# A change to a kernel

A Trainium2 kernel in raw Bass. Each change is traced through the code before it is run; then its result is given, and at the end why.

## The inputs

From the reference program:

~~~python
kernel_name = 'mk_gps_d4_gnn_r16_3df359'
~~~

The reference program's inputs, by name, type and shape:

~~~text
x: float32 [512, 768]
src: int32 [16384]
dst: int32 [16384]
L0_gnn_W1: float32 [768, 6144]
L0_gnn_a_src1: float32 [8, 768]
L0_gnn_a_dst1: float32 [8, 768]
L0_gnn_b1: float32 [6144]
L0_gnn_W2: float32 [6144, 768]
L0_gnn_a_src2: float32 [1, 768]
L0_gnn_a_dst2: float32 [1, 768]
L0_gnn_b2: float32 [768]
L0_mix_ln1_g: float32 [768]
L0_mix_ln1_b: float32 [768]
L0_mix_qkv_w: float32 [768, 2304]
L0_mix_qkv_b: float32 [2304]
L0_mix_w_orf: float32 [12, 64, 384]
L0_mix_proj_w: float32 [768, 768]
L0_mix_proj_b: float32 [768]
L0_mix_ln2_g: float32 [768]
L0_mix_ln2_b: float32 [768]
L0_mix_fc1_w: float32 [768, 3072]
L0_mix_fc1_b: float32 [3072]
L0_mix_fc2_w: float32 [3072, 768]
L0_mix_fc2_b: float32 [768]
L0_ffn_input_ids: int32 [1, 128]
L0_ffn_gate_w: float32 [768, 8]
L0_ffn_gate_bias: float32 [8]
L0_ffn_w1: float32 [8, 768, 192]
L0_ffn_w2: float32 [8, 192, 768]
L0_ffn_w3: float32 [8, 768, 192]
L0_ffn_w1s: float32 [768, 192]
L0_ffn_w2s: float32 [192, 768]
L0_ffn_w3s: float32 [768, 192]
L1_gnn_W1: float32 [768, 768]
L1_gnn_a_src1: float32 [8, 96]
L1_gnn_a_dst1: float32 [8, 96]
L1_gnn_b1: float32 [768]
L1_gnn_W2: float32 [768, 768]
L1_gnn_a_src2: float32 [1, 768]
L1_gnn_a_dst2: float32 [1, 768]
L1_gnn_b2: float32 [768]
L1_mix_ln_gamma: float32 [768]
L1_mix_ln_beta: float32 [768]
L1_mix_w_qkv: float32 [2304, 768]
L1_mix_w_proj: float32 [768, 768]
L1_mix_b_proj: float32 [768]
L1_ffn_fc1_w: float32 [192, 768]
L1_ffn_fc1_b: float32 [192]
L1_ffn_fc2_w: float32 [768, 192]
L1_ffn_fc2_b: float32 [768]
L1_ffn_gate_pair: float32 [6, 2, 768]
L1_ffn_atom_in_w: float32 [5, 192, 768]
L1_ffn_atom_in_b: float32 [5, 192]
L1_ffn_atom_out_w: float32 [5, 768, 192]
L1_ffn_atom_out_b: float32 [5, 768]
L1_ffn_balance_bias: float32 [6, 2]
L2_gnn_W: float32 [768, 768]
L2_gnn_b: float32 [768]
L2_mix_Wq: float32 [768, 768]
L2_mix_bq: float32 [768]
L2_mix_Wk: float32 [768, 768]
L2_mix_bk: float32 [768]
L2_mix_Wv: float32 [768, 768]
L2_mix_bv: float32 [768]
L2_mix_Wo: float32 [768, 768]
L2_mix_bo: float32 [768]
L2_ffn_shared_gate: float32 [768, 1536]
L2_ffn_shared_up: float32 [768, 1536]
L2_ffn_shared_down: float32 [1536, 768]
L2_ffn_routed_gate: float32 [3, 768, 1536]
L2_ffn_routed_up: float32 [3, 768, 1536]
L2_ffn_routed_down: float32 [3, 1536, 768]
L2_ffn_router_w: float32 [768, 3]
L2_ffn_routing_bias: float32 [3]
L3_gnn_W: float32 [768, 768]
L3_gnn_b: float32 [768]
L3_mix_qkv_w: float32 [768, 2304]
L3_mix_qkv_b: float32 [2304]
L3_mix_proj_w: float32 [768, 768]
L3_mix_proj_b: float32 [768]
L3_mix_fc1_w: float32 [768, 3072]
L3_mix_fc1_b: float32 [3072]
L3_mix_fc2_w: float32 [3072, 768]
L3_mix_fc2_b: float32 [768]
L3_mix_ln1_w: float32 [768]
L3_mix_ln1_b: float32 [768]
L3_mix_ln2_w: float32 [768]
L3_mix_ln2_b: float32 [768]
L3_ffn_router_w: float32 [768, 8]
L3_ffn_w1: float32 [8, 768, 192]
L3_ffn_b1: float32 [8, 192]
L3_ffn_w2: float32 [8, 192, 768]
L3_ffn_b2: float32 [8, 768]
~~~

## The kernel

This version passes the check below. Parts that the changes do not touch are left out, as marked.

~~~python
from contextlib import ExitStack, contextmanager
import concourse.bass as bass
import numpy as np
from concourse import mybir
F32 = mybir.dt.float32
F32R = mybir.dt.float32r
BF16 = mybir.dt.bfloat16
I32 = mybir.dt.int32
I16 = mybir.dt.int16
ALU = mybir.AluOpType
ACT = mybir.ActivationFunctionType
AX_X = mybir.AxisListType.X
P = 128
N = 512
D = 768
KC = D // P
NT = N // P
# ... lines 18 to 22 left out
GAT = 8
# ... lines 24 to 49 left out
class Side:
# ... lines 51 to 63 left out
    def loop(self, what, n):
        key = f"{what}/{self.name}"
        self.per = self.events.get(key, {})
        before, held = dict(self.seen), dict(self.pending)
# ... lines 68 to 107 left out
    "mlp3/act": {"tile_for_act": 6, "act_own": 6},
# ... lines 109 to 120 left out
def build(nc, t, out, only=None, LOOP_EVENTS={}):
# ... lines 122 to 130 left out
    with ctx:
# ... lines 132 to 141 left out
        aux = sb("aux", [P, 4, N])
        with ExitStack() as s:
            A, B, H = ((sb(f"{n}_hi", [P, KC, N], F32R, s), sb(f"{n}_lo", [P, KC, N], F32R, s)) for n in "ABH")
        exp_02, head_f, exp_1 = ((sb(f"{n}_0", [P, KC, N]), sb(f"{n}_1", [P, KC, N])) for n in ("exp_02", "head_f", "exp_1"))
# ... lines 146 to 152 left out
        row = sb("row", [P, N])
# ... lines 154 to 162 left out
        ident = sb("ident", [P, P])
        ones = sb("ones", [P, P])
        ones_r = sb("ones_r", [P, P], F32R)
        ones_b = sb("ones_b", [P, 2], BF16)
        nv = sb("nv", [P, 16, NT])
        al = sb("al", [P, 2, NT, GAT])
        gat_v = sb("gat_v", [P, 4, NT, GAT])
# ... lines 170 to 174 left out
        with ExitStack() as s:
            edge_w = [sb(f"edge_w{u}", [P, NT, N], F32, s) for u in range(2)]
# ... lines 177 to 211 left out
        ps = ctx.enter_context(nc.psum_tensor("ps", [P, 8, N], F32))
        scr_n = scr[:, :, :].rearrange("p k n -> p (k n)").rearrange("p (m d) -> p m d", m=NT)
        hidden = exp_1[0]
        counts_f = exp_02[0]
        spread = w1_ring[:, :, :].rearrange("p a d -> p (a d)")[:, 0:NT * N].rearrange("p (m n) -> p m n", m=NT)
# ... lines 217 to 223 stand in the diff
        def w1_slot(n):
            return w1_ring[:, n] if n < 4 else w1_last[:, :]
        W1_RING, W1_EARLY = 5, 4
# ... lines 227 to 244 left out
        w_high, w_split, w_used = sem("w_high"), sem("w_split"), sem("w_used")
# ... lines 246 to 258 left out
        logits_out, row_terms, row_sets = sem("logits_out"), sem("row_terms"), sem("row_sets")
        exps_merged, inv_made = sem("exps_merged"), sem("inv_made")
# ... lines 261 to 263 left out
        def _(sp):
# ... lines 265 to 270 left out
            for n, (first, count, whole, before) in enumerate(stretches):
# ... lines 272 to 275 left out
                freed, freed_turns = raw_used if whole else w_split, before + count
                with sp.Fori(1, count) as i:
                    for b in range(6):
                        sp.wait_ge(freed, i * 6 + (before * 6 + b - 5))
                        load(i + first, b)
        @block.gpsimd
        def _(pool):
            pool.memset(ident[:, :], 0.0).then_inc(pool_done, 1)
            pool.wait_ge(pool_done, 1)
            pool.affine_select(out=ident[:, :], in_=ident[:, :], compare_op=ALU.not_equal, fill=1.0, base=0,
# ... lines 286 to 289 left out
            pool.memset(ones_b[:, :], 1.0).then_inc(setup_done, 1)
            pool.memset(nv[:, :, :], 0.0).then_inc(setup_done, 1)
            def split(turn, n, b):
                pool.wait_ge(raw_in[b], turn * 16 + 16)
                if n > 0:
                    pool.wait_ge(w_used, n * 6 + (b - 5))
# ... lines 296 to 307 left out
        def _(pe):
            S = Side(pe, "pe", None, LOOP_EVENTS)
            S.pending = {}
            def use(b):
                if S.pending.get(b):
                    reader = S.pending.pop(b)
                    pe.wait_ge(bank_free[reader][b], S.due(bank_free[reader][b]))
            def done(mm, b, reader):
                mm.then_inc(tile_for[reader], 1)
                S.pending[b] = reader
            def blocks(n=1):
                pe.wait_ge(w_split, S.due(w_split, n))
            owed = [0]
            def blocks_used(n=1, last=True):
                if not last:
                    owed[0] += n
                    return
                pe.matmul(ps[0:2, 7, 0:2], ones_b[:, :], ones_b[:, :], start=True, stop=True,
                          skip_group_check=True).then_inc(w_used, n)
# ... lines 327 to 329 left out
            def whole_block_used(last=False):
                raw_owed[0] += 1
                if last:
                    raw_given_back(pe.matmul(ps[0:2, 7, 0:2], ones_b[:, :], ones_b[:, :], start=True, stop=True,
                                             skip_group_check=True))
# ... lines 335 to 340 left out
            def mm3(o, wh, wl, xh, xl, first, last):
                mm = pe.matmul(o, wh, xh, start=first, stop=False, skip_group_check=True)
                if owed[0]:
                    mm.then_inc(w_used, owed[0])
# ... lines 345 to 347 left out
            def tile_t(b, g, j, X, reader, chunks=range(KC), c0=0, c1=N, since=None, mid=None):
                use(b)
                for n, k in enumerate(chunks):
                    if since:
                        pe.wait_ge(dve_to_pe, since[k])
# ... lines 353 to 359 left out
            def turn_t(X, reader, since=None, last=True, staged=False, after=None, behind_chunk=None, halfway=None):
                if since:
                    blocks(3)
                    if staged:
                        pe.wait_ge(dve_to_pe, since[2])
                    for j in range(3):
                        use(j)
                    for k in range(KC):
                        pe.wait_ge(dve_to_pe, since[k])
                        for j in range(3):
                            mm = mm3(ps[:, j], w_hi[:, 0, j, k], w_lo[:, 0, j, k], X[0][:, k], X[1][:, k], k == 0, k == KC - 1)
                            if k == KC - 1:
                                done(mm, j, reader)
                        if behind_chunk:
                            behind_chunk(k)
                    blocks_used(3, False)
                    if after:
                        after(2)
                for g in range(1 if since else 0, 2):
                    for j in range(3):
                        blocks()
                        tile_t(3 * g + j, g, j, X, reader, mid=(lambda: halfway(3 * g + j)) if halfway else None)
                        blocks_used(1, last and g == 1 and j == 2)
                        if after:
                            after(3 * g + j)
            def turn_n(X, reader, mid=None, since=None, last=True):
                if since:
# ... lines 387 to 389 left out
                    for k in range(KC):
                        pe.wait_ge(dve_to_pe, since[k])
# ... lines 392 to 424 left out
            def norm(since=None):
                use(6)
                for j in range(KC):
                    if since:
                        pe.wait_ge(dve_to_pe, since[j])
                    elif j in S.pending:
                        pe.wait_ge(bank_free["dve"][j], S.seen.get(bank_free["dve"][j].name, 0) + 1)
                    mm = pe.matmul(ps[:, 6], ones[:, :], norm_src[0][:, j], start=j == 0, stop=j == KC - 1,
                                   skip_group_check=True)
                done(mm, 6, "dve")
                use(7)
                for j in range(KC):
                    pe.wait_ge(act_to_pe, S.due(act_to_pe))
                    mm = pe.matmul(ps[:, 7], ones[:, :], aux[:, j % 4], start=j == 0, stop=j == KC - 1,
                                   skip_group_check=True)
# ... lines 440 to 477 left out
            def gat_den():
                use(6)
                for m in range(NT):
                    pe.wait_ge(dve_to_pe, S.due(dve_to_pe))
                    pe.matmul(ps[:, 6], ones_r[:, :], e_hi[:, m], start=m == 0, stop=False, skip_group_check=True)
                    mm = pe.matmul(ps[:, 6], ones_r[:, :], e_lo[:, m], start=False, stop=m == NT - 1,
                                   skip_group_check=True)
# ... lines 485 to 501 left out
            def x_to_nodes(units):
                for u in units:
                    half, w = divmod(u, KC)
# ... lines 505 to 510 left out
            def head_den():
                use(7)
                for m in range(NT):
                    pe.wait_ge(e_split, S.due(e_split))
                    pe.matmul(ps[:, 7], ones_r[:, :], e_hi[:, m], start=m == 0, stop=False, skip_group_check=True)
                    mm = pe.matmul(ps[:, 7], ones_r[:, :], e_lo[:, m], start=False, stop=m == NT - 1,
                                   skip_group_check=True)
# ... lines 518 to 576 left out
            def linear_attention(X, what):
                with S.loop(what, 3) as i:
# ... lines 579 to 597 left out
                    for g in range(2):
                        pe.wait_ge(dve_to_pe, S.due(dve_to_pe))
                        use(6 + g)
                        for m in range(NT):
                            mm = pe.matmul(ps[:, 6 + g, 0:P + 2], k_n[:, g, m], v_n[:, g, m], start=m == 0, stop=m == NT - 1,
                                           skip_group_check=True)
# ... lines 604 to 613 left out
            def performer(X):
# ... lines 615 to 647 left out
                def keys_values(c, h):
                    use(6)
                    for r in range(3):
                        for m in range(NT):
                            mm = pe.matmul(ps[:, 6, r * 68:r * 68 + 66], k_feat[:, m, r * P:r * P + P],
                                           v_at(c // 3, m)[:, 2 * (c % 3) + h], start=m == 0, stop=m == NT - 1,
                                           skip_group_check=True)
# ... lines 655 to 701 left out
            def combine_rows():
                pe.wait_ge(dve_to_pe, S.due(dve_to_pe))
                use(6)
                for m in range(NT):
                    mm = pe.transpose(ps[0:16, 6, m * P:m * P + P], comb_n[:, m], ident[:, :])
                done(mm, 6, "dve")
            def experts(X, what, n, per_chunk):
                def expert(first):
                    turn_t(X, "act", normed, last=False)
                    if first:
                        combine_rows()
                    pe.wait_ge(dve_to_pe, S.due(dve_to_pe))
                    if not per_chunk:
                        use(6)
                        done(pe.matmul(ps[:, 6], sel_now[:, 0:P], comb_t[:, :], start=True, stop=True), 6, "dve")
                    for g in range(2):
                        for j in range(3):
                            blocks()
                            f = 3 * g + j
                            tile_t(f, g, j, X, "dve")
                            if per_chunk:
                                use(6)
                                done(pe.matmul(ps[:, 6], sel_now[:, f * P:f * P + P], comb_t[:, :], start=True, stop=True),
                                     6, "dve")
                            blocks_used(1, False)
                    turn_t(H, "dve", chunks_due())
                expert(True)
                with S.loop(what, n - 1):
                    expert(False)
            def transposes(src, reader, dst_tile_free=True):
                for j in range(KC):
                    use(j)
                    for m in range(NT):
                        mm = pe.transpose(ps[:, j, m * P:m * P + P], src(m, j), ident[:, :])
                    done(mm, j, reader)
            def degrees():
                pe.wait_ge(dve_to_pe, S.due(dve_to_pe))
                use(0)
                for m in range(NT):
                    mm = pe.matmul(ps[:, 0], ones[:, :], counts_f[:, m], start=m == 0, stop=m == NT - 1, skip_group_check=True)
                done(mm, 0, "dve")
            def to_nodes(src):
                for g in range(2):
                    for m in range(NT):
                        b = (4 * g + m) % 6
                        use(b)
                        for c in range(3):
                            mm = pe.transpose(ps[:, b, c * P:c * P + P], src[:, 3 * g + c, m * P:m * P + P], ident[:, :])
# ... lines 750 to 752 left out
            for e in range(EC):
                pe.wait_ge(hot_made, e + 1)
                for m in range(NT):
                    mm = pe.matmul(ps[:, m], hot[:, e % 4, 0, m * P:m * P + P], hot[:, e % 4, 1, :], start=e == 0,
                                   stop=e == EC - 1, skip_group_check=True)
# ... lines 758 to 762 left out
            for m in range(NT):
                use(4 + m % 2)
                for k in range(NT):
                    mm = pe.transpose(ps[:, 4 + m % 2, k * P:k * P + P], aux[:, k, m * P:m * P + P], ident[:, :])
# ... lines 767 to 770 left out
            def gat_logits():
                pe.wait_ge(u_split, S.due(u_split))
                use(6)
                for k in range(KC):
                    pe.wait_ge(dve_to_pe, plain[k])
# ... lines 776 to 788 stand in the diff
                pe.wait_ge(row_terms, half + 1)
# ... lines 790 to 805 stand in the diff
                    blocks(3)
                    for m in range(NT):
                        t = 4 * g + m
                        b = (0, 1, 4, 5)[t % 4]
                        use(b)
                        c = slice(m * P, m * P + P)
                        for k in range(KC):
                            mm = mm3(ps[:, b, 0:384].rearrange("p (j c) -> p j c", j=3), A[0][:, k, c], A[1][:, k, c],
                                     w_hi[:, g, :, k], w_lo[:, g, :, k], k == 0, k == KC - 1)
                        done(mm, b, "act")
                        between(t)
                    blocks_used(3, False)
            def gat_product(h):
                b = h % 2
                use(b)
                for k in range(NT):
                    pe.wait_ge(dve_to_pe, S.due(dve_to_pe))
                for m in range(NT):
                    for k in range(NT):
                        mm = pe.matmul(ps[:, b, m * P:m * P + C2], e_one[h % 4](k)[:, m * P:m * P + P],
                                       head_n[k // 2][:, k % 2, h], start=k == 0, stop=k == NT - 1, skip_group_check=True)
# ... lines 827 to 830 left out
            def norm_of(src, since=None):
                norm_src[0] = src
                norm(since)
            ran = lambda p: p in parts
            if part("mix0"):
                turn_t(H, "dve", performer(B))
                norm_of(acc)
                for i in range(3):
                    turn_t(B, "act", None if i else normed, last=False)
                    for j in range(KC):
                        S.pending.pop(j)
                    turn_t(H, "dve", chunks_due(), staged=True)
                turn_t(B, "act", last=False, after=lambda f: attention_terms() if f == 3 else
# ... lines 844 to 846 left out
                turn_t(H, "dve", chunks_due(), last=False, staged=True,
                       after=lambda f: x_to_nodes(range(4 * f - 12, 4 * f - 8)) if f >= 3 else None,
                       behind_chunk=lambda k: head_rows() if k == 0 else None)
# ... lines 850 to 854 left out
                for h in range(GAT):
# ... lines 856 to 861 left out
                    if h + 1 < GAT:
                        turn_n(H, "dve", last=False)
# ... lines 864 to 869 left out
            if part("ffn0"):
                norm_of(x)
                router_t(A, R0, 8)
                experts(A, "experts0", 2, True)
                for j in range(2):
                    blocks()
                    tile_t(j, 0, j, A, "act")
                    blocks_used(1, False)
                pe.wait_ge(dve_to_pe, S.due(dve_to_pe))
                for j in range(2):
# ... lines 880 to 883 left out
                    blocks_used(1, False)
                blocks(2)
                for f in range(KC):
                    use(f)
                    for c in range(2):
# ... lines 889 to 891 left out
                        mm = mm3(ps[:, f], w[0], w[1], H[0][:, c], H[1][:, c], c == 0, c == 1)
                    done(mm, f, "dve")
                blocks_used(2)
            norm_src[0] = x
            plain = norm_twice()
# ... lines 897 to 920 stand in the diff
                    if h + 4 < GAT:
                        gat_head_rows(h + 4)
                unpend()
# ... lines 924 to 926 left out
                turn_n(H, "act", since=chunks_due())
# ... lines 928 to 931 left out
            if part("ffn1"):
# ... lines 933 to 935 left out
                for k in range(KC):
                    mm = pe.matmul(ps[:, 6, 0:30], ones[:, :], aux[:, k % 4, (k // 4) * 32:(k // 4) * 32 + 30],
                                   start=k == 0, stop=k == KC - 1, skip_group_check=True)
                done(mm, 6, "dve")
                turn = first_turn("ffn1")
                for n in range(2):
                    for f in range(KC):
# ... lines 943 to 946 left out
                        for k in range(KC):
                            if q == 0:
                                pe.wait_ge(dve_to_pe, normed[k])
                            mm = pe.matmul(ps[:, f, c], raw[:, f // 3, f % 3, k], acc[:, k, c], start=k == 0,
                                           stop=k == KC - 1, skip_group_check=True)
# ... lines 952 to 957 left out
                for n in range(2):
                    for f in range(KC):
                        whole_block(turn + 2 + n, f)
                        if n == 0:
                            use(f)
                            for k in range(2):
                                if f == 0:
                                    pe.wait_ge(act_to_pe, S.due(act_to_pe))
                                mm = pe.matmul(ps[:, f], raw[:, f // 3, f % 3, k], scr[:, k], start=k == 0, stop=k == 1,
                                               skip_group_check=True)
# ... lines 968 to 973 left out
                        for k in range(2, KC) if n == 0 else range(KC):
                            mm = pe.matmul(o, raw[:, f // 3, f % 3, k], scr[:, 3, (6 * n + k) * 8 - 16:(6 * n + k) * 8 - 8],
                                           start=k == (2 if n == 0 else 0), stop=k == KC - 1, skip_group_check=True)
# ... lines 977 to 979 left out
                for f in range(KC):
                    mm = pe.matmul(ps[:, 6, 96 + f * 8:104 + f * 8], atom_b[:, f * P:f * P + P], cls_w[:, :], start=True,
                                   stop=True, skip_group_check=True)
# ... lines 983 to 985 left out
            if part("gnn2"):
                turn_n(A, "act", since=normed)
                graph_t("dve", True)
            if part("mix2"):
                turn_t(H, "dve", linear_attention(A, "attention2"))
# ... lines 991 to 1004 left out
            if part("ffn3"):
# ... lines 1006 to 1041 left out
                for n in range(3):
                    if n == 0:
                        pe.wait_ge(act_to_pe, S.due(act_to_pe))
                    for f in range(KC):
                        whole_block(turn + 3 + n, f)
                        use(f)
                        for e in range(3 * n, min(3 * n + 3, 8)):
                            for h in range(2):
                                k, q = 2 * (e - 3 * n) + h, 2 * e + h
                                mm = pe.matmul(ps[:, f, e * 64:e * 64 + 64], raw[:, f // 3, f % 3, k],
                                               hidden[:, q // 8, q % 8 * 64:q % 8 * 64 + 64], start=h == 0, stop=h == 1,
                                               skip_group_check=True)
# ... lines 1054 to 1068 left out
        def _(act):
# ... lines 1070 to 1072 left out
            def freed(ins, b):
                ins.then_inc(bank_free["act"][b], 1)
                act.wait_ge(bank_free["act"][b], S.due(bank_free["act"][b]))
# ... lines 1076 to 1091 left out
            def norm(src, dst, X, beta=None):
# ... lines 1093 to 1098 left out
                act.activation(row[:, :], row[:, :], ACT.Sqrt).then_inc(act_to_dve, 1)
                if X:
                    for j in range(KC):
                        act.wait_ge(dve_to_act, S.due(dve_to_act))
                        bias = {"bias": col(beta, j)} if beta else {}
                        act.activation(X[0][:, j], dst[:, j], ACT.Identity, **bias).then_inc(act_to_dve, 1)
            def norm_twice(beta):
# ... lines 1106 to 1113 left out
                act.activation(row[:, :], row[:, :], ACT.Sqrt).then_inc(act_to_dve, 1)
                for j in range(KC):
                    act.wait_ge(dve_to_act, S.due(dve_to_act))
                    act.activation(B[0][:, j], acc[:, j], ACT.Identity, bias=col(beta, j)).then_inc(act_to_dve, 1)
# ... lines 1118 to 1130 left out
            def edge_weights():
                act.wait_ge(tile_for["act"], S.due(tile_for["act"], 2))
                for m in range(NT):
# ... lines 1134 to 1137 left out
                    e2 = act.activation(aux[:, q + 1], ps[:, 3], ACT.Exp, bias=nv[:, 3, m:m + 1])
                    if m < NT - 1:
                        e2.then_inc(act_to_dve, 1)
                    else:
                        freed(e2, 3)
# ... lines 1143 to 1145 left out
            def head_output(bias, from_psum=False):
                for s in range(KC + 1):
                    if s < KC:
# ... lines 1149 to 1155 left out
                        act.activation(aux[:, q], src, ACT.Exp, bias=bias(s))
                        r = act.activation(aux[:, q + 1], src, ACT.Relu, bias=bias(s))
# ... lines 1158 to 1162 left out
                    if s >= 1:
                        act.wait_ge(dve_to_act, S.due(dve_to_act))
                        act.activation(H[0][:, s - 1], scr[:, s - 1], ACT.Identity, bias=-1.0).then_inc(act_to_dve, 1)
# ... lines 1166 to 1189 left out
            def gelu_turn(i, slots=True):
                for j in range(KC):
# ... lines 1192 to 1195 left out
                    S.step(act.activation(ps[:, j], ps[:, j], ACT.Gelu_apprx_tanh, bias=col("L0_mix_fc1_b", i * KC + j)))
                    act.copy(H[0][:, j], ps[:, j]).then_inc(act_to_dve, 1)
# ... lines 1198 to 1202 left out
            def gat_feature(u):
                g, m = divmod(u, NT)
                b = (0, 1, 4, 5)[u % 4]
                act.wait_ge(tile_for["act"], S.due(tile_for["act"]))
                freed(act.copy(head_n[m // 2][:, m % 2, 4 * g:4 * g + 4, 0:C1],
# ... lines 1208 to 1219 stand in the diff
                freed(e2, b + 1)
                act.wait_ge(bank_free["act"][b], S.due(bank_free["act"][b]))
                mark(act_to_dve)
            def gat_scaled(h):
                accn = acc[:, :, :].rearrange("p k n -> p (k n)").rearrange("p (m d) -> p m d", m=NT)
                act.wait_ge(inv_made, h + 1)
                for m in range(NT):
                    ins = act.activation(accn[:, m, h * C1:h * C1 + C1], ps[:, h % 2, m * P:m * P + C1], ACT.Identity,
                                         scale=gat_inv[:, h % 2, m:m + 1])
                freed(ins, h % 2)
# ... lines 1230 to 1232 left out
            def head_weights(h):
                act.wait_ge(tile_for["act"], S.due(tile_for["act"], 2))
                for m in range(NT):
                    q = 2 * (m % 2)
                    e1 = act.activation(aux[:, q], ps[:, 6], ACT.Exp, bias=al[:, 0, m, h:h + 1])
                    if m == NT - 1:
                        freed(e1, 6)
                    e2 = act.activation(aux[:, q + 1], ps[:, 7], ACT.Exp, bias=nv[:, 3, m:m + 1])
                    if m < NT - 1:
                        e2.then_inc(exps_made, 1)
                    else:
                        freed(e2, 7)
# ... lines 1245 to 1251 left out
            def head_elu(h):
                for s in range(KC + 1):
                    if s < KC:
                        b = col("L0_gnn_b1", h * KC + s)
                        act.wait_ge(tile_for["act"], S.due(tile_for["act"]))
                        S.step(act.activation(elu_exp[:, s], ps[:, s], ACT.Exp, bias=b))
                        act.activation(ps[:, s], ps[:, s], ACT.Relu, bias=b).then_inc(act_to_dve, 1)
                    if s >= 1:
                        act.wait_ge(dve_to_act, S.due(dve_to_act))
                        act.activation(H[0][:, s - 1], ps[:, s - 1], ACT.Identity, bias=-1.0).then_inc(act_to_dve, 1)
            def x_nodes():
                for u in range(2 * KC):
                    half, w = divmod(u, KC)
                    o = x_n[:, :, :].rearrange("p m d -> p (m d)") if half == 0 else A[0][:, :, :].rearrange("p k n -> p (k n)")
# ... lines 1266 to 1268 left out
            def performer():
# ... lines 1270 to 1278 left out
                for s in range(-1, 2 * KC):
                    c, h = divmod(s, 2)
                    for m in range(NT if s >= 0 else 0):
                        act.wait_ge(tile_for["act"], S.due(tile_for["act"]))
                        freed(act.activation(k_feat[:, m], ps[:, 3 + bank, 0:ORF], ACT.Exp), 3 + bank)
# ... lines 1284 to 1317 left out
            def gelu_mlp(what, bias, func):
                with S.loop(what, 4) as i:
                    for j in range(KC):
                        act.wait_ge(tile_for["act"], S.due(tile_for["act"]))
                        S.step(act.activation(ps[:, j], ps[:, j], func, bias=col(bias, i * KC + j)))
                        act.copy(H[0][:, j], ps[:, j]).then_inc(act_to_dve, 1)
            def experts(what, n):
                with S.loop(what, n) as i:
                    gated_high(KC)
            def gated_high(chunks):
# ... lines 1328 to 1330 left out
                for j in range(chunks):
                    high(H[0][:, j], scr[:, j])
            def router_exp():
                act.wait_ge(dve_to_act, S.due(dve_to_act))
                act.activation(gate_s[:, 1], gate_s[:, 0], ACT.Exp).then_inc(act_to_dve, 1)
# ... lines 1336 to 1345 left out
            act.copy(ident_r[:, :], ident[:, :])
# ... lines 1347 to 1373 left out
            if "ffn0" in parts:
# ... lines 1375 to 1379 left out
                act.activation(gate_s[:, 2], gate_s[:, 1], ACT.Exp, scale=-1.0).then_inc(act_to_dve, 1)
# ... lines 1381 to 1389 left out
                experts("experts0", 2)
                act.wait_ge(w1_free, GAT_W1 + 1 + KC)
                act.copy(u_hi[:, :, :], u_all[:, :, :]).then_inc(u_high, 1)
                gated_high(2)
            norm_twice("L1_mix_ln_beta")
            if "mix1" in parts:
# ... lines 1396 to 1410 stand in the diff
                load_rows(ROW_L1B)
                act.wait_ge(dve_to_act, S.due(dve_to_act))
                features_n()
                edge_weights()
            if "ffn1" in parts:
# ... lines 1416 to 1421 left out
                act.activation(rt[:, 3, 0:6], rt[:, 2, 0:6], ACT.Exp).then_inc(act_to_dve, 1)
                for q in range(12):
                    act.wait_ge(tile_for["act"], S.due(tile_for["act"]))
                    b = col("L1_ffn_in_b", q)
                    if q < 2:
                        freed(act.activation(scr[:, q], ps[:, q], ACT.Gelu, bias=b), q)
                        mark(act_to_pe)
                    else:
                        freed(act.activation(scr[:, 2, q * 8 - 16:q * 8 - 8], ps[:, q % 6, 0:8], ACT.Gelu, bias=b), q % 6)
                mark(act_to_dve)
                act.wait_ge(dve_to_act, S.due(dve_to_act))
                act.activation(row[:, :], row[:, :], ACT.Sqrt).then_inc(act_to_dve, 1)
# ... lines 1434 to 1444 left out
            if "ffn2" in parts:
                norm(x, acc, A)
                act.wait_ge(dve_to_act, S.due(dve_to_act))
                act.activation(gate_s[:, 2, :, 0:3], gate_s[:, 1, :, 0:3], ACT.Exp, scale=-1.0).then_inc(act_to_dve, 1)
                act.dma_start(sel[0:16, :], t["sel2"]).then_inc(sel_in, 16)
                experts("experts2", 8)
# ... lines 1451 to 1460 left out
            if "ffn3" in parts:
# ... lines 1462 to 1471 left out
                act.activation(gate_s[:, 2], gate_s[:, 1], ACT.Exp).then_inc(act_to_dve, 1)
# ... lines 1473 to 1477 left out
                for q in range(16):
                    act.wait_ge(tile_for["act"], S.due(tile_for["act"]))
                    c, c0 = slice(q % 8 * 64, q % 8 * 64 + 64), 64 * (q // 2)
                    freed(act.activation(hidden[:, q // 8, c], ps[:, q % 6, c0:c0 + 64], ACT.Gelu_apprx_tanh,
                                         bias=col("L3_ffn_b1", q)), q % 6)
# ... lines 1483 to 1499 left out
        def _(dve):
# ... lines 1501 to 1504 left out
            def freed(ins, b):
                ins.then_inc(bank_free["dve"][b], 1)
                dve.wait_ge(bank_free["dve"][b], S.due(bank_free["dve"][b]))
# ... lines 1508 to 1545 left out
            def norm_twice(src, eps, eps_2, gamma, beta):
# ... lines 1547 to 1569 left out
                for j in range(KC):
                    dve.tensor_tensor(acc[:, j], scr[:, j], row[:, :], ALU.mult).then_inc(dve_to_act, 1)
# ... lines 1572 to 1574 left out
            def first_norm(e):
# ... lines 1576 to 1610 left out
                if e % 3 == 1 and 0 <= j < KC:
                    dve.tensor_tensor(acc[:, j], scr[:, j], row[:, :], ALU.mult).then_inc(dve_to_act, 1)
# ... lines 1613 to 1742 left out
            def aggregated():
                for s in range(KC + 1):
                    if s < KC:
                        dve.wait_ge(tile_for["dve"], S.due(tile_for["dve"]))
                        dve.tensor_tensor(ps[:, s], ps[:, s], row[:, :], ALU.mult).then_inc(dve_to_act, 1)
# ... lines 1748 to 1777 left out
            def add_t(dst, bias=None, tiles=range(KC)):
                for j in tiles:
                    dve.wait_ge(tile_for["dve"], S.due(tile_for["dve"]))
                    if bias:
                        ins = dve.scalar_tensor_tensor(out=dst[:, j], in0=ps[:, j], scalar=col(bias, j), in1=dst[:, j],
                                                       op0=ALU.add, op1=ALU.add)
                    else:
                        ins = dve.tensor_tensor(dst[:, j], ps[:, j], dst[:, j], ALU.add)
                    freed(ins, j)
# ... lines 1787 to 1815 left out
            def performer():
# ... lines 1817 to 1846 left out
                def out_low(c):
                    dve.wait_ge(act_to_dve, S.due(act_to_dve))
                    dve.tensor_tensor(H[1][:, c], aux[:, 3], H[0][:, c], ALU.subtract).then_inc(dve_to_pe, 1)
# ... lines 1850 to 1871 left out
            def proj(bias):
                attention_vectors(range(W1_EARLY - 1))
                for j in range(KC):
                    dve.wait_ge(tile_for["dve"], S.due(tile_for["dve"]))
                    freed(dve.scalar_tensor_tensor(out=acc[:, j], in0=ps[:, j], scalar=col(bias, j), in1=acc[:, j],
# ... lines 1877 to 1879 left out
            def linear_attention(what, eps):
# ... lines 1881 to 1886 left out
                with S.loop(what, 3) as i:
                    for g in range(2):
                        c = bass.ds(i * 256 + g * P, P)
                        for half in range(2):
                            b = 3 * g + 1 + half
                            dve.wait_ge(tile_for["dve"], S.due(tile_for["dve"]))
                            for m in range(2):
                                o = m * 256
                                dve.tensor_tensor(aux[:, half, m * P:m * P + P], ps[:, b, o:o + P], rows[:, 0, c], ALU.add)
                                ins = dve.tensor_tensor(v_n[:, g, 2 * half + m, 0:P], ps[:, b, o + P:o + 2 * P],
# ... lines 1897 to 1899 left out
                        for half in range(2):
                            dve.wait_ge(act_to_dve, S.due(act_to_dve))
                            dve.scalar_tensor_tensor(
                                out=k_n[:, g, 2 * half:2 * half + 2].rearrange("p m c -> p (m c)"),
                                in0=scr[:, 2 + half, 0:256], scalar=1.0, in1=scr[:, 2 + half, 256:512], op0=ALU.min,
# ... lines 1905 to 1913 left out
                    for g in range(2):
                        dve.wait_ge(tile_for["dve"], S.due(tile_for["dve"], 2))
                        freed(dve.tensor_scalar(row[:, :], ps[:, 3 * g + 1], eps, None, ALU.add), 3 * g + 1)
                        S.step(dve.reciprocal(row[:, :], row[:, :]))
                        freed(dve.tensor_tensor(aux[:, 2 + g], ps[:, 3 * g], row[:, :], ALU.mult), 3 * g)
                        mark(dve_to_act)
                    for g in range(2):
                        dve.wait_ge(act_to_dve, S.due(act_to_dve))
                        f = bass.ds(2 * i + g, 1)
                        dve.tensor_tensor(H[1][:, f].rearrange("p o n -> p (o n)"), aux[:, 2 + g],
                                          H[0][:, f].rearrange("p o n -> p (o n)"), ALU.subtract).then_inc(dve_to_pe, 1)
                mark(rows_free)
            def gelu_mlp(what, bias):
                for j in range(KC):
                    ins = dve.scalar_tensor_tensor(out=x[:, j], in0=acc[:, j], scalar=col(bias, j), in1=x[:, j],
                                                   op0=ALU.add, op1=ALU.add)
                S.step(ins)
                with S.loop(what, 4) as i:
                    for j in range(KC):
                        low(H, j, ps[:, j])
                    add_t(x)
            def experts(what, n, limit, per_chunk, beside=None):
                def expert(i):
                    dve.tensor_copy(sel_now[:, :], sel[:, bass.ds(i * D, D)]).then_inc(dve_to_pe, 1) if per_chunk else \
                        dve.tensor_copy(sel_now[:, 0:P], sel[:, bass.ds(i * P, P)]).then_inc(dve_to_pe, 1)
# ... lines 1939 to 1944 stand in the diff
                        else:
                            dve.wait_ge(tile_for["dve"], S.due(tile_for["dve"]))
                            freed(dve.tensor_tensor(scr[:, j], scr[:, j], ps[:, j], ALU.mult), j)
                            dve.tensor_tensor(scr[:, j], scr[:, j], row[:, :], ALU.mult).then_inc(dve_to_act, 1)
                        if j >= 1:
# ... lines 1950 to 1956 stand in the diff
                        expert(i)
                else:
                    with S.loop(what, n) as i:
                        expert(i)
            def gat_vectors(blocks):
                for k in blocks:
                    if k == 0:
                        dve.wait_ge(rows_in, S.due(rows_in, 16))
                    dve.wait_ge(w1_in[k % 4], (w1_loads(k % 4) + k // 4 + 1) * 16)
                    for r in range(2):
                        product = flat[:, r * D:r * D + D]
                        S.step(dve.tensor_tensor(product, w1_ring[:, k % 4], rows[:, r], ALU.mult))
                        ins = dve.tensor_reduce(u_all[:, k, r * GAT:r * GAT + GAT], product.rearrange("p (h c) -> p h c", h=GAT),
                                                AX_X, ALU.add)
                        if r == 0:
                            S.step(ins)
                    ins.then_inc(w1_free, 1)
                    dve.wait_ge(w1_free, GAT_W1 + 2 + k)
                if KC - 1 in blocks:
                    mark(rows_free)
            most, total, top, src_02 = (gat_v[:, n] for n in range(4))
            def gat_logits():
# ... lines 1979 to 1988 stand in the diff
                for m in range(NT):
                    ins = dve.tensor_tensor_reduce(scr[:, m], ps[:, 6 + h % 2], no_edge[:, m], 1.0, -3e38, ALU.add, ALU.max,
                                                   most[:, m, h:h + 1])
                freed(ins, 6 + h % 2)
            def gat_terms(half):
                c = slice(4 * half, 4 * half + 4)
                S.step(dve.tensor_tensor(total[:, :, c], al[:, 1, :, c], most[:, :, c], ALU.add))
                S.step(dve.scalar_tensor_tensor(out=top[:, :, c], in0=total[:, :, c], scalar=0.2, in1=total[:, :, c], op0=ALU.mult,
                                                op1=ALU.max))
                dve.tensor_tensor(gat_r[:, half, :, 0:4], al[:, 1, :, c], top[:, :, c], ALU.subtract)
                S.step(dve.scalar_tensor_tensor(out=gat_r[:, half, :, 4:8], in0=al[:, 1, :, c], scalar=0.2, in1=top[:, :, c],
                                                op0=ALU.mult, op1=ALU.subtract))
                mark(row_terms)
            def gat_targets(half, b):
                dve.wait_ge(tile_for["dve"], S.due(tile_for["dve"]))
                freed(dve.tensor_copy(aux[0:8, 2 + half], ps[0:8, b]), b)
                mark(row_sets)
            def gat_weights(h):
                for m in range(NT + 1):
# ... lines 2008 to 2014 stand in the diff
                        dve.scalar_tensor_tensor(out=e, in0=e, scalar=1.0, in1=counts[:, m - 1], op0=ALU.min, op1=ALU.mult)\
                           .then_inc(dve_to_pe, 1)
            def gat_inverse(h):
                inv = gat_inv[:, h % 2]
                dve.wait_ge(tile_for["dve"], S.due(tile_for["dve"]))
                S.step(dve.tensor_scalar(inv, ps[:, h % 2, :].rearrange("p (m c) -> p m c", m=NT)[:, :, C1], 1e-16, None, ALU.add))
                dve.reciprocal(inv, inv).then_inc(inv_made, 1)
# ... lines 2022 to 2043 left out
            def router_logits(n):
                dve.wait_ge(tile_for["dve"], S.due(tile_for["dve"]))
                freed(dve.tensor_copy(row[0:n, :], ps[0:n, 6]), 6)
# ... lines 2047 to 2083 left out
            if "mix0" in parts:
# ... lines 2085 to 2091 left out
                for i in range(3):
                    for j in range(KC):
                        low(H, j, ps[:, j])
# ... lines 2095 to 2099 left out
                for j in range(3):
                    low(H, j, ps[:, j])
# ... lines 2102 to 2104 left out
                for r in range(2):
                    ins = dve.tensor_copy(al[:, r], ps[:, 6, 0:64].rearrange("p (m r h) -> p m r h", m=NT, r=2)[:, :, r])
                freed(ins, 6)
                head_source(0)
                low(H, 3, ps[:, 3])
                head_rows(0)
                low(H, 4, ps[:, 4])
                low(H, 5, ps[:, 5])
# ... lines 2113 to 2116 left out
                add_t(x)
# ... lines 2118 to 2148 left out
            if "ffn0" in parts:
# ... lines 2150 to 2157 left out
                dve.scalar_tensor_tensor(out=gate_s[:, 5], in0=gate_s[:, 0], scalar=0.0, in1=gate_s[:, 4], op0=ALU.max,
                                         op1=ALU.add).then_inc(dve_to_act, 1)
                dve.wait_ge(act_to_dve, S.due(act_to_dve))
                for m in range(NT):
# ... lines 2162 to 2169 stand in the diff
                S.step(dve.tensor_tensor(gat_sel[0:16], ones[0:16, :].unsqueeze(1).to_broadcast([16, GAT, P]),
                                         ident[0:16, 0:GAT].unsqueeze(2).to_broadcast([16, GAT, P]), ALU.mult))
                for j in range(2):
                    clamped(j, j, 10.0)
                for j in range(2):
                    low(H, j, scr[:, j])
                add_t(x)
            norm_twice(x, 1e-5, 1e-5, "L1_mix_ln_gamma", "L1_mix_ln_beta")
            if "mix1" in parts:
                linear_attention("attention1", 1e-6)
                for v in head_n:
# ... lines 2181 to 2208 stand in the diff
                features_n(lambda m: terms(sn, m))
                source_row()
                target_rows()
                edge_weights()
# ... lines 2213 to 2501 left out
~~~

## The check

Each version is built for the chip and then run in the instruction-level simulator with its race detector on. The run must end, and the outputs must be finite and agree with the reference within bounds. A version can fail by a data race, a semaphore race, a deadlock, NaN or inf, wrong values, a read of memory that it has not written, or a refusal by the build. The simulator fills memory that was never written with NaN and refuses most reads of bytes that still belong to an earlier tile.

## Change 1, to the kernel above

~~~diff
--- before.py
+++ after.py
@@ -217,7 +217,9 @@
         elu_exp = exp_02[1]
         gat_sel = w1_ring[:, :, :].rearrange("p a d -> p (a d)")[:, NT * N:NT * N + GAT * P].rearrange("p (h c) -> p h c", h=GAT)
         e_one = [lambda m: edge_w[0][:, m], lambda m: exp_1[0][:, m], lambda m: exp_1[1][:, m], lambda m: spread[:, m]]
-        e_slope = [lambda m: edge_w[1][:, m], lambda m: exp_1[m // 2][:, 4 + m % 2]]
+        e_slope = [lambda m: edge_w[1][:, m], lambda m: exp_1[m // 2][:, 4 + m % 2], lambda m: exp_02[0][:, m],
+                   lambda m: exp_02[1][:, m]]
+        slope_of = [0, 1, 0, 1, 2, 3, 0, 1]
         GAT_W1 = GAT * KC
         x_n_lo = A[0][:, :, :].rearrange("p k n -> p (k n)").rearrange("p (m d) -> p m d", m=NT)
         diag = scr[:, 4:6].rearrange("p a n -> p (a n)").rearrange("p (m c) -> p m c", m=NT)
@@ -776,13 +778,14 @@
                     mm = mm3(ps[0:2 * GAT, 6], u_hi[:, k], u_lo[:, k], A[0][:, k], A[1][:, k], k == 0, k == KC - 1)
                 done(mm, 6, "dve")
             def gat_terms():
-                pe.wait_ge(logits_out, 1)
-                use(7)
-                for m in range(NT):
-                    mm = pe.transpose(ps[:, 7, m * 16:m * 16 + 16], row[0:16, m * P:m * P + P], ident[0:16, 0:16])
-                done(mm, 7, "dve")
+                use(5)
+                for m in range(NT):
+                    mm = pe.transpose(ps[:, 5, m * 16:m * 16 + 16], row[0:16, m * P:m * P + P], ident[0:16, 0:16])
+                done(mm, 5, "dve")
             def gat_source(h):
                 b = 6 + h % 2
+                if h == 0:
+                    pe.wait_ge(logits_out, 1)
                 use(b)
                 done(pe.matmul(ps[:, b], gat_sel[0:16, h], row[0:16, :], start=True, stop=True), b, "dve")
             def gat_targets(half, b):
@@ -790,16 +793,16 @@
                 use(b)
                 for m in range(NT):
                     mm = pe.transpose(ps[0:8, b, m * P:m * P + P], gat_r[:, half, m], ident[:, :])
-                    if owed[0]:
-                        mm.then_inc(w_used, owed[0])
-                        owed[0] = 0
-                        mm = None
                 done(mm, b, "dve")
             def gat_head_rows(h):
                 pe.wait_ge(row_sets, h // 4 + 1)
                 for r in range(2):
                     b = (6 if h % 2 else 2) + r
                     use(b)
+                    if owed[0]:
+                        pe.matmul(ps[0:2, b, 0:2], ones_b[:, :], ones_b[:, :], start=True, stop=True,
+                                  skip_group_check=True).then_inc(w_used, owed[0])
+                        owed[0] = 0
                     done(pe.matmul(ps[:, b], gat_sel[0:8, 4 * r + h % 4], aux[0:8, 2 + h // 4], start=True, stop=True), b, "act")
             def gat_features(between):
                 for g in range(2):
@@ -897,24 +900,34 @@
             if part("mix1"):
                 since = linear_attention(B, "attention1")
                 gat_logits()
-                turn_t(H, "dve", since, last=False,
-                       behind_chunk=lambda k: gat_terms() if k == 3 else gat_source(k - 4) if k >= 4 else None,
-                       halfway=lambda f: gat_source(f - 1))
+                def beside_projection(f, half=False):
+                    if (f, half) == (4, True):
+                        gat_source(4)
+                        gat_source(5)
+                    if (f, half) == (5, True):
+                        gat_targets(0, 1)
+                    if (f, half) == (5, False):
+                        gat_source(6)
+                        gat_source(7)
+                        gat_head_rows(0)
+                def behind_chunk(k):
+                    if k == 3:
+                        gat_source(0)
+                        gat_source(1)
+                        gat_terms()
+                    if k == 5:
+                        gat_source(2)
+                        gat_source(3)
+                turn_t(H, "dve", since, last=False, behind_chunk=behind_chunk, after=beside_projection,
+                       halfway=lambda f: beside_projection(f, True))
             if part("gnn1"):
                 def beside_features(t):
-                    if t == 0:
-                        gat_targets(0, 7)
-                        gat_source(5)
                     if t == 1:
-                        gat_head_rows(0)
-                        gat_source(6)
-                    if t == 2:
-                        gat_source(7)
-                    if t in (3, 5):
-                        gat_head_rows(t // 2)
+                        gat_targets(1, 4)
+                    if t in (1, 2):
+                        gat_head_rows(t)
                 gat_features(beside_features)
                 gat_head_rows(3)
-                gat_targets(1, 4)
                 pe.wait_ge(act_to_pe, S.due(act_to_pe))
                 for h in range(GAT):
                     gat_product(h)
@@ -1208,12 +1221,13 @@
                                ps[:, b, 0:384].rearrange("p (h c) -> p h c", h=4)), b)
             def gat_exps(h):
                 b = 6 if h % 2 else 2
-                if h >= 2:
-                    act.wait_ge(exps_merged, NT * (h - 1))
+                before = [u for u in range(h) if slope_of[u] == slope_of[h]]
+                if before:
+                    act.wait_ge(exps_merged, NT * (before[-1] + 1))
                 act.wait_ge(tile_for["act"], S.due(tile_for["act"], 2))
                 for m in range(NT):
                     e1 = act.activation(e_one[h % 4](m), ps[:, b], ACT.Exp, bias=al[:, 0, m, h:h + 1])
-                    e2 = act.activation(e_slope[h % 2](m), ps[:, b + 1], ACT.Exp, bias=gat_v[:, 3, m, h:h + 1])
+                    e2 = act.activation(e_slope[slope_of[h]](m), ps[:, b + 1], ACT.Exp, bias=gat_v[:, 3, m, h:h + 1])
                     if m < NT - 1:
                         e2.then_inc(act_to_dve, 1)
                 e1.then_inc(bank_free["act"][b], 1)
@@ -1396,15 +1410,17 @@
                 load_rows(ROW_KV1)
                 linear_attention("attention1", "zero")
             if "gnn1" in parts:
+                gat_exps(0)
                 for u in range(2 * NT):
                     gat_feature(u)
-                    if u in (1, 3, 5):
-                        gat_exps(u // 2)
+                    if u in (1, 2):
+                        gat_exps(u)
                 mark(act_to_pe)
-                for h in range(3, GAT):
+                gat_exps(3)
+                for h in range(4, GAT):
                     gat_exps(h)
-                    gat_scaled(h - 3)
-                for h in range(GAT - 3, GAT):
+                    gat_scaled(h - 4)
+                for h in range(GAT - 4, GAT):
                     gat_scaled(h)
                 mark(act_to_pe)
                 head_output(lambda j: col("L1_gnn_b1", j), True)
@@ -1939,6 +1955,8 @@
                     if not per_chunk:
                         dve.wait_ge(tile_for["dve"], S.due(tile_for["dve"]))
                         freed(dve.tensor_copy(row[:, :], ps[:, 6]), 6)
+                    if beside:
+                        beside(2 * i)
                     for j in range(KC):
                         if per_chunk:
                             clamped(j, j, limit)
@@ -1950,7 +1968,7 @@
                             low(H, j - 1, scr[:, j - 1])
                     low(H, KC - 1, scr[:, KC - 1])
                     if beside:
-                        beside(i)
+                        beside(2 * i + 1)
                     add_t(x)
                 if beside:
                     for i in range(n):
@@ -1979,10 +1997,11 @@
                 dve.wait_ge(tile_for["dve"], S.due(tile_for["dve"]))
                 freed(dve.tensor_copy(row[0:16, :], ps[0:16, 6]), 6)
                 mark(logits_out)
+            def gat_logit_columns():
                 dve.wait_ge(tile_for["dve"], S.due(tile_for["dve"]))
                 for r in range(2):
-                    ins = dve.tensor_copy(al[:, r], ps[:, 7, 0:64].rearrange("p (m r h) -> p m r h", m=NT, r=2)[:, :, r])
-                freed(ins, 7)
+                    ins = dve.tensor_copy(al[:, r], ps[:, 5, 0:64].rearrange("p (m r h) -> p m r h", m=NT, r=2)[:, :, r])
+                freed(ins, 5)
                 S.step(dve.tensor_scalar(src_02, al[:, 0], 0.2, None, ALU.mult))
             def gat_maxima(h):
                 dve.wait_ge(tile_for["dve"], S.due(tile_for["dve"]))
@@ -2008,7 +2027,8 @@
                     if m < NT:
                         e = e_one[h % 4](m)
                         dve.wait_ge(act_to_dve, S.due(act_to_dve))
-                        dve.tensor_tensor(e, e, e_slope[h % 2](m), ALU.max).then_inc(exps_merged, 1)
+                        dve.scalar_tensor_tensor(out=e, in0=e, scalar=1.0, in1=e_slope[slope_of[h]](m), op0=ALU.min, op1=ALU.max)\
+                           .then_inc(exps_merged, 1)
                     if m >= 1:
                         e = e_one[h % 4](m - 1)
                         dve.wait_ge(exps_merged, S.due(exps_merged))
@@ -2162,8 +2182,7 @@
                     ins = dve.tensor_tensor(gate_s[:, 10, m], gate_s[:, 6, m], vecs[:, V_GATE:V_GATE + 8], ALU.add)
                 S.step(ins)
                 combine(8, gate_s[:, 6], gate_s[:, 10])
-                gat_vectors(range(4))
-                experts("experts0", 2, 10.0, True, lambda i: gat_vectors(range(4, KC)) if i == 0 else None)
+                experts("experts0", 2, 10.0, True, lambda n: gat_vectors((range(4), range(4, KC))[n]) if n < 2 else None)
                 dve.tensor_copy(sel_now[:, 0:2 * P], sel[:, 2 * D:2 * D + 2 * P]).then_inc(dve_to_pe, 1)
                 dve.wait_ge(u_high, S.due(u_high))
                 dve.tensor_tensor(u_lo[:, :, :], u_all[:, :, :], u_hi[:, :, :], ALU.subtract).then_inc(u_split, 1)
@@ -2181,28 +2200,28 @@
                     dve.memset(v[:, :, :, C1:C2], 1.0)
                 gat_logits()
                 gat_maxima(0)
+                gat_maxima(1)
+                gat_logit_columns()
                 add_t(x, "L1_mix_b_proj", range(3))
-                gat_maxima(1)
                 gat_maxima(2)
-                for f in range(3, KC):
-                    add_t(x, "L1_mix_b_proj", [f])
-                    if f < KC - 1:
-                        gat_maxima(f)
-                    if f == 3:
-                        gat_terms(0)
+                gat_maxima(3)
+                gat_terms(0)
+                add_t(x, "L1_mix_b_proj", [3])
+                gat_maxima(4)
+                gat_maxima(5)
+                add_t(x, "L1_mix_b_proj", [4])
+                gat_targets(0, 1)
+                add_t(x, "L1_mix_b_proj", [5])
             if "gnn1" in parts:
-                gat_targets(0, 7)
-                for h in range(5, GAT):
-                    gat_maxima(h)
+                gat_maxima(6)
+                gat_maxima(7)
                 gat_terms(1)
-                gat_weights(0)
-                gat_weights(1)
                 gat_targets(1, 4)
-                for h in range(2, GAT):
+                for h in range(GAT):
                     gat_weights(h)
-                    if h >= 3:
-                        gat_inverse(h - 3)
-                for h in range(GAT - 3, GAT):
+                    if h >= 2:
+                        gat_inverse(h - 2)
+                for h in range(GAT - 2, GAT):
                     gat_inverse(h)
                 head_output(True)
                 mark(dve_to_act)
~~~

### Trace

1. The diff, hunk by hunk.
 - `e_slope` grows to four sets (two on `exp_02`), and `slope_of` maps heads to sets.
 - PE `gat_terms` moves from bank 7 to bank 5, and the `logits_out` wait moves to `gat_source(0)`.
 - The `w_used` debt moves from `gat_targets` to a dummy matmul in `gat_head_rows`.
 - PE mix1 and gnn1 call order changes: banks 1, 2, 3, 4, 5, 6, 7.
 - ACT `gat_exps` waits and writes by set; ACT gnn1 order changes, and `gat_scaled` lags by four.
 - DVE `beside` is called twice per expert, and `gat_vectors(range(4))` moves inside.
 - `gat_logit_columns` is split out; the merge becomes a `scalar_tensor_tensor`; DVE gnn1 order changes.

2. Does the PE's `tile_for["dve"]` order match the DVE's? PE: `gat_logits` (6); at k=3 source 0, source 1, terms (5). At k=5 the three `done` calls for tiles 0, 1, 2 come before `behind_chunk(5)`, then sources 2, 3. Tile 3 follows; halfway in f=4, sources 4, 5, then tile 4. Halfway in f=5, targets(0,1), then tile 5, then sources 6, 7; at t=1, targets(1,4). DVE: logits, maxima 0, 1, columns, add_t 0-2, maxima 2, 3, add_t 3, maxima 4, 5, add_t 4, targets(0,1), add_t 5, maxima 6, 7, targets(1,4). The two lists agree item by item.

3. Can those waits cycle? Source 2 needs bank 6 back from maxima 0, source 4 from maxima 2, source 6 from maxima 4; each precedes on the DVE. Tile 5's `use(5)` needs the columns' `freed(ins, 5)`, which comes before add_t 0. targets(0,1) waits `row_terms` 1; `gat_terms(0)` on the DVE needs maxima 0-3 and the columns only. `gat_head_rows(0)` waits `row_sets` 1, marked after add_t 4 and targets(0), both already fed. No cycle.

4. `gat_terms` reads `row[0:16]` without its old wait. `gat_source(0)` runs earlier on the same queue with `pe.wait_ge(logits_out, 1)`, so the row is written.

5. The weight debt. In `turn_t(..., last=False)` each next `mm3` pays the previous debt, so one block remains after tile 5. `blocks_used` runs before `after(5)`, so `owed[0]` is 1 in `gat_head_rows(0)`. `use(2)` has waited, then the dummy matmul into `ps[0:2, 2, 0:2]` raises `w_used`. The Trainium skill states that matmuls start and complete in program order, so the block's readers are done. The real matmul follows with `start=True` and overwrites the four cells. After the features `owed[0]` is 3 and `gat_head_rows(3)` pays it in bank 6, after `use(6)`. At heads 1 and 2 the debt is zero, as feature matmuls took it. The counts balance.

6. ACT order against PE order. PE: rows 0, feature 0, feature 1, rows 1, feature 2, rows 2, features 3-7, rows 3. ACT: exps 0, features 0, 1, exps 1, feature 2, exps 2, features 3-7, exps 3. These agree. Rows 2 reuse banks 2, 3 after exps 0; rows 3 reuse 6, 7 after exps 1. Bank 4 at t=1 goes to targets and `use(4)` at t=2 waits for the DVE copy. That copy needs only maxima 6, 7 and `gat_terms(1)`.

7. Is exps(0) too early for its inputs? `al` and `src_02` are finished on the DVE before targets(0), whose `row_sets` the PE awaited before rows 0. `edge_w[0]` and `edge_w[1]` are written after rows 0, hence after the whole H projection on the PE. The allocations sharing these bytes are in lines left out; between this point and the old one the printed work is features, add_t 5 and maxima 6-7, none naming such a buffer.

8. The slope sets. Heads 0, 2, 6 use set 0; heads 1, 3, 7 set 1; head 4 set 2; head 5 set 3. exps(2) waits for 4, exps(3) for 8, exps(6) for 12, exps(7) for 16. `gat_weights` raises `exps_merged` four times per head, so each wait covers the last reader of the set.

9. `exp_02` follows the `ExitStack` that held A, B, H, so sets 2 and 3 apparently lie on A's bytes. Is A still read? `gat_logits` and `gat_features` read A. exps(4) comes on ACT after `gat_feature(7)`, whose wait covers the last feature matmul. After that gnn1 runs `turn_n(H, ...)`; the printed lines show no A reader before A is made again. `counts_f` also names `exp_02[0]`, but `gat_weights` reads `counts`, a different name, and A's own data would have overwritten `counts_f` earlier. Closed on what is printed.

10. exps(4) now precedes `gat_scaled(0)`, and it overwrites `e_one[0]`, which product 0 reads. Formerly `gat_scaled(0)` stood between them. exps(4) waits two `tile_for["act"]` from `gat_head_rows(4)`, called after `gat_product(0)` in the PE loop. In-order matmul completion makes that sufficient. Head 5 follows product 1, head 6 product 2, head 7 product 3.

11. Deadlock in the head loop. DVE: weights 0, 1, 2, inverse 0, weights 3, inverse 1, weights 4, inverse 2, and so on. Inverse 0 needs product 0, which needs weights 0 and the ACT mark after features; ACT exps(2) needs merged 4. exps(4) needs product 0; scaled 0 needs inverse 0. Product 2 needs bank 0 from scaled 0. exps(6) needs rows 6 after product 2; scaled 2 needs inverse 2, which follows weights 4, fed by exps(4). In the last trips inverse 5 needs product 5, which needs scaled 3, which follows exps(7) after product 3. Everything advances.

12. `gat_inv` slot 0: inverse 2 waits for product 2, which on the reading of bank 0 as ACT-freed comes after scaled 0 has read it. The lines that set this pending (827-830) are left out; the diff leaves them unchanged.

13. The merge: max(min(e,1), slope), then min(.,1)*counts. For any e this equals min(max(e, slope),1)*counts. Both inputs are SBUF fp32.

14. `beside`: i=0 gives n=0 and 1, the two ranges; i=1 gives 2 and 3, which do nothing. `gat_vectors(range(4))` now follows only the `sel_now` copy, ahead of any `clamped` call, so `flat` is as free as before. `w1_free` is still raised in the order k=0 to 5.

15. `unpend()` is left out. After the loop bank 4 is now pending to ACT rather than the DVE, like banks 0, 1 and 5; its body cannot be judged.

16. Weighing: no printed line gives a fault. The riskiest new access is exps(4) writing `e_one[0]` and `exp_02[0]` before `gat_scaled(0)`. It is closed by `gat_head_rows(h + 4)` standing after `gat_product(h)` on the PE. The forecast is a pass, with some residue for the hidden aliases and `unpend`.

Verdict before the run: it passes the check (chance of passing: 84 in 100).

### Result

The version passed the check. It also gave the right result on a Trainium2 chip.

## Why change 1 passed

A near version failed with a data race:

~~~text
PsumBankConflict: PSUM bank conflict (core 0): Activation READ(ps) and the earlier PE WRITE(ps) both use PSUM bank 5, partitions 0-31, and nothing orders them: the earlier instruction is PE instruction #6738 and engine Activation is only synchronized with PE instructions through #6737.
Prior Instruction I-10301 :  PE Matmult out=[dt.float32@ps_set+2944:[[4096, 2], [1, 2]]] in=[dt.bfloat16@ones_b_set:[[2, 128], [1, 2]], dt.bfloat16@ones_b_set:[[2, 128], [1, 2]]] start_tensor_calc=True stop_tensor_calc=True tile_size=(128, 32) tile_position=(0, 0)  update:S[w_used]+=3
[cut]
~~~

From that version to this one:

~~~diff
--- before.py
+++ after.py
@@ -800,6 +800,9 @@
                     b = (6 if h % 2 else 2) + r
                     use(b)
-                    mm = pe.matmul(ps[:, b], gat_sel[0:8, 4 * r + h % 4], aux[0:8, 2 + h // 4], start=True, stop=True)
-                    done(mm, b, "act")
+                    if owed[0]:
+                        pe.matmul(ps[0:2, b, 0:2], ones_b[:, :], ones_b[:, :], start=True, stop=True,
+                                  skip_group_check=True).then_inc(w_used, owed[0])
+                        owed[0] = 0
+                    done(pe.matmul(ps[:, b], gat_sel[0:8, 4 * r + h % 4], aux[0:8, 2 + h // 4], start=True, stop=True), b, "act")
             def gat_features(between):
                 for g in range(2):
@@ -813,11 +816,7 @@
                             mm = mm3(ps[:, b, 0:384].rearrange("p (j c) -> p j c", j=3), A[0][:, k, c], A[1][:, k, c],
                                      w_hi[:, g, :, k], w_lo[:, g, :, k], k == 0, k == KC - 1)
-                        if t == 2 * NT - 1:
-                            pe.matmul(ps[0:2, b, 384:386], ones_b[:, :], ones_b[:, :], start=True, stop=True,
-                                      skip_group_check=True).then_inc(w_used, 3)
                         done(mm, b, "act")
                         between(t)
-                    if g == 0:
-                        blocks_used(3, False)
+                    blocks_used(3, False)
             def gat_product(h):
                 b = h % 2
~~~

The easiest thing to break was the repayment of `w_used`. `gat_targets` no longer pays it; here an extra dummy matmul does, and that matmul also writes PSUM. In `gat_head_rows` it comes after `use(b)`, so the bank has been given back. It also stands before the real matmul into the same bank, whose `done(..., b, "act")` gives ACT its signal. The Trainium skill states that matmuls complete in program order, so that signal covers the dummy write too.

The near version put the dummy in `gat_features`, at `t == 2 * NT - 1`, between the last `mm3` and `done(mm, b, "act")`. `mm` was still the earlier matmul, so ACT was released by that one while the dummy write stayed unordered. The message fits: the output starts at 2944 = 5*512 + 384, which is bank 5, columns 384:386, and it updates `w_used` by 3. ACT is synchronized only through PE #6737, and the write is #6738. The columns are not the features' `0:384`, but the message's rule goes by bank and partitions, and the Trainium skill says that disjoint columns of one bank still collide.

In the passing version `blocks_used(3, False)` leaves 3 owed, and `gat_head_rows(3)` pays it in bank 6, ahead of the matmul that signals ACT.

The trace in hindsight. The forecast was right. Step 5 decided it: it has the dummy after `use` and before the real matmul. It does not say that `done` sits on that later matmul, which is what orders ACT's read.
Step 5 is false in one reason: "At heads 1 and 2 the debt is zero, as feature matmuls took it". `gat_head_rows(0)` had already set `owed[0] = 0`, and heads 1 and 2 run at t=1 and t=2, before the first group adds its 3; the matmuls at t=4 take that 3.
Steps 7, 9, 12, 14 and 15 rested partly on left-out lines: buffer placement, bank bookkeeping, `flat` and `unpend`. The pass settles these for the simulated run, and the chip run gave the right result.

To carry over. When a dummy matmul is added to carry a semaphore increment, check that it follows the wait that frees its PSUM bank and precedes the matmul whose increment releases that bank's reader, even if it writes other columns.
